# A change to a kernel

A Trainium2 kernel in raw Bass. Each change is traced through the code before it is run; then its result is given, and at the end why.

## The inputs

From the reference program:

~~~python
kernel_name = 'mk_flamingo_gated_d1_seqx_r8_f01f62'
~~~

The reference program's inputs, by name, type and shape:

~~~text
x: float32 [4, 256, 256]
fside_BxS2xS2_0: float32 [4, 256, 256]
ctx_1024: float32 [4, 256, 128]
g_xattn: float32 [1]
g_ffn: float32 [1]
L0_ffn_expert_wealth: float32 [8]
L0_ffn_conf_W: float32 [8, 256]
L0_ffn_conf_b: float32 [8]
L0_ffn_base_gate: float32 [256, 896]
L0_ffn_base_up: float32 [256, 896]
L0_ffn_base_down: float32 [896, 256]
L0_ffn_gate_A: float32 [8, 256, 64]
L0_ffn_gate_B: float32 [8, 64, 896]
L0_ffn_up_A: float32 [8, 256, 64]
L0_ffn_up_B: float32 [8, 64, 896]
L0_ffn_down_A: float32 [8, 896, 64]
L0_ffn_down_B: float32 [8, 64, 256]
~~~

## The kernel

This version passes the check below. Parts that the changes do not touch are left out, as marked.

~~~python
from contextlib import ExitStack
import concourse.bass as bass
from concourse import mybir
ALU = mybir.AluOpType
ACT = mybir.ActivationFunctionType
F32 = mybir.dt.float32
F32R = mybir.dt.float32r
I32 = mybir.dt.int32
U32 = mybir.dt.uint32
BF16 = mybir.dt.bfloat16
AX_X = mybir.AxisListType.X
P = 128
EPS = 1e-6
LN_EPS = 1e-5
QMAX = 127.0
ROUND = 1.5 * 2.0 ** 23
BIG = 3.0e38
GE = 2
def pair_tiles(pairs, groups):
    return (pairs + groups * (P - 1)) // P
def products_of(m):
    def split_product(outs, hi, lo, whi, wlo, first, last):
        n = len(outs)
        for i in range(n):
            m.matmul(outs[i], hi, whi[i], start=first, stop=False, skip_group_check=True)
        for i in range(n):
            m.matmul(outs[i], hi, wlo[i], start=False, stop=False, skip_group_check=True)
        for i in range(n):
            ins = m.matmul(outs[i], lo, whi[i], start=False, stop=last, skip_group_check=True)
        return ins
    return split_product
def build(nc, x, fside, ctxw, g_xattn, g_ffn, wealth, conf_W, conf_b,
          base_gate, base_up, base_down, gate_A, gate_B, up_A, up_B, down_A, down_B, xn, gun, yg, out):
    NB, S, H = x.shape
    I2 = ctxw.shape[2]
    E, _, R = gate_A.shape
    I = base_gate.shape[1]
    ER = E * R
    SCALING = 16.0 / 64.0
    TB = S // P
    NT = NB * TB
    HC, EC, IC = H // P, ER // P, I // P
    IH = I // 2
    K = 2
    NG = K * NT
    PAIRS = NG * P
    G = E // GE
    GR = GE * R
    PT = pair_tiles(PAIRS, G)
    assert yg.shape[0] == PAIRS + PT * P and GR == P and NG * P == 2 * NB * S
    assert PT % 2 == 1
    assert TB == 2 and HC == 2 and I2 == P and ER == 512 and IH <= 512 and fside.shape[1] == S
    stack = ExitStack()
    with stack:
        def sem(name):
            return stack.enter_context(nc.semaphore(name))
        def sb(name, shape, dt=F32, scope=stack):
            return scope.enter_context(nc.sbuf_tensor(name, shape, dt))
        def ps(name, shape, dt=F32, scope=stack):
            return scope.enter_context(nc.psum_tensor(name, shape, dt))
        xs_all = sb("x_resid", [P, NT, H])
        ident = sb("ident", [P, P])
        identb = sb("identb", [P, P], BF16)
        WB_hi = sb("WB_hi", [P, 2, G, I], F32R)
        WB_lo = sb("WB_lo", [P, 2, G, I], F32R)
        WA_hi = sb("WA_hi", [P, HC, 2, G, GR], F32R)
        WA_lo = sb("WA_lo", [P, HC, 2, G, GR], F32R)
        WdA_hi = sb("WdA_hi", [P, IC, G, GR], F32R)
        WdA_lo = sb("WdA_lo", [P, IC, G, GR], F32R)
        WdB_hi = sb("WdB_hi", [P, G, H], F32R)
        WdB_lo = sb("WdB_lo", [P, G, H], F32R)
        RING, RW = 4, 512
        raw = sb("raw", [P, RING, RW])
        gid = sb("gid", [1, PT], I32)
        dest = sb("dest", [P, PT], I32)
        tok = sb("tok", [P, PT], I32)
        mask = sb("mask", [P, PT, GE])
        share = sb("share", [P, K, NT])
        gates = sb("gates", [P, 2])
        base_scope = ExitStack()
        Wbase_hi = sb("Wbase_hi", [P, 2, HC, I], F32R, base_scope)
        Wbase_lo = sb("Wbase_lo", [P, 2, HC, I], F32R, base_scope)
        part1 = ExitStack()
        with part1:
            def s1(name, shape, dt=F32):
                return sb(name, shape, dt, part1)
            ones = s1("ones", [P, P])
            bst = s1("bst", [P, NT, 6])
            mv = s1("mv", [P, NT, 2])
            rstd = s1("rstd", [P, NT])
            amx = s1("amx", [P, 2, NB, HC])
            s_rs = s1("s_rs", [P, 2, NB, HC])
            tmp8 = s1("tmp8", [P, NB, HC])
            am1 = s1("am1", [P, NB, 4])
            inv1 = s1("inv1", [P, NB, 4])
            sc1 = s1("sc1", [P, NB, 4])
            amx2 = s1("amx2", [P, 2, NB])
            s_rs2 = s1("s_rs2", [P, 2, NB])
            tmp4 = s1("tmp4", [P, NB])
            am2 = s1("am2", [P, NB, 4])
            inv2 = s1("inv2", [P, NB, 4])
            sc2 = s1("sc2", [P, NB, 4])
            sc2g = s1("sc2g", [P, NB, TB])
            bst2 = s1("bst2", [P, NT, 6])
            mv2 = s1("mv2", [P, NT, 2])
            rstd2 = s1("rstd2", [P, NT])
            cW = s1("cW", [E, H])
            cWT_hi = s1("cWT_hi", [P, HC, E], F32R)
            cWT_lo = s1("cWT_lo", [P, HC, E], F32R)
            rows = s1("rows", [P, 2, E])
            gin = s1("gin", [P, 2])
            warm = s1("warm", [P, 1])
            rounder = s1("rounder", [P, 2])
            bids = s1("bids", [P, NT, E])
            eq = s1("eq", [P, NT, E])
            pick = s1("pick", [P, K, NT, E])
            pickb = s1("pickb", [P, NG, G], BF16)
            gp = s1("gp", [P, NG, G])
            par = s1("par", [P, NG])
            before = s1("before", [P, P])
# ... lines 121 to 135 left out
            attile = s1("attile", [P, NG, PT])
            attrib = s1("attrib", [P, NG, 4, PT], BF16)
            sorted_ = s1("sorted", [P, 4, PT])
            destf = s1("destf", [P, PT])
            past = s1("past", [1, PT, G])
            gidf = s1("gidf", [1, PT])
            best = s1("best", [P, 2, NT])
            key = s1("key", [P, NT])
            down = s1("down", [P, E])
            dif = s1("dif", [P, NT])
            quant = ExitStack()
            with quant:
                q1 = sb("q1", [P, 4, NB, H], F32, quant)
                q2 = sb("q2", [P, NB, 4, I2], F32, quant)
                q1i = sb("q1i", [P, 2, 4, H], BF16, quant)
                q1T = sb("q1T", [P, 2, 2, HC, S], BF16, quant)
                q2i = q1i[:, :, 0:2, :].rearrange("p r i (a q) -> p r (i a) q", a=2)
                q2T = q1T[:, :, :, 0, :]
                hq = sb("hq", [P, 2, TB, S], F32, quant)
                wrow = sb("wrow", [P, 2, S], F32, quant)
                diag = sb("diag", [P, 4, P], F32, quant)
            quant = ExitStack()
            with quant:
                sb("x2_rows", [P, 2, NB, H], F32, quant)
                x2T_hi = sb("x2T_hi", [P, NB, HC, S], F32R, quant)
                x2T_lo = sb("x2T_lo", [P, NB, HC, S], F32R, quant)
                brow = sb("brow", [P, 2, 2, I], F32, quant)
                early = ExitStack()
                with early:
                    confT = sb("confT", [E, NB, S], F32, early)
                atrow = sb("atrow", [P, NG, P], BF16, quant)
        part2 = ExitStack()
        with part2:
            def s2(name, shape, dt=F32):
                return sb(name, shape, dt, part2)
            xin = s2("xin", [P, H])
            xT_hi = s2("xT_hi", [P, HC, P], F32R)
            xT_lo = s2("xT_lo", [P, HC, P], F32R)
            xa = s2("xa", [P, 2, GE, R])
            xaT_hi = s2("xaT_hi", [P, 2, P], F32R)
            xaT_lo = s2("xaT_lo", [P, 2, P], F32R)
            Wd_hi = s2("Wd_hi", [P, IC, H + GR], F32R)
            Wd_lo = s2("Wd_lo", [P, IC, H + GR], F32R)
            gb = s2("gb", [P, I])
            hbuf = s2("hbuf", [P, I])
            hT_hi = s2("hT_hi", [P, IC, P], F32R)
            hT_lo = s2("hT_lo", [P, IC, P], F32R)
            zb = s2("zb", [P, GE, R])
            zT_hi = s2("zT_hi", [P, P], F32R)
            zT_lo = s2("zT_lo", [P, P], F32R)
            yb = s2("yb", [P, H])
        base_scope.close()
        bin_scope = ExitStack()
        with bin_scope:
            bin_ = sb("bin", [P, 2, 2, I], F32, bin_scope)
        part3 = ExitStack()
        with part3:
            yr = sb("yr", [P, K, NT, H], F32, part3)
        psum = ExitStack()
        with psum:
            A = [ps(f"bank{i}", [P, 512], F32, psum) for i in range(8)]
        X2 = [A[3], A[4], A[5], A[7]]
        psum = ExitStack()
        with psum:
            Ab = [ps(f"bankb{i}", [P, 1024], BF16, psum) for i in range(8)]
        psum = ExitStack()
        with psum:
            pG = ps("pG", [P, 2, 512], F32, psum)
            pU = ps("pU", [P, 2, 512], F32, psum)
            pT = ps("pT", [P, 2, 512], F32, psum)
            pY = ps("pY", [P, 512], F32, psum)
            pX = ps("pX", [P, 512], F32, psum)
        d_c, d_small = sem("d_c"), sem("d_small")
        d_x, d_w = [sem(f"d_x{b}") for b in range(NB)], [sem(f"d_w{b}") for b in range(NB)]
        d_xn = sem("d_xn")
        d_raw = [sem(f"d_raw{i}") for i in range(RING)]
        s_ident, s_identb, s_ones, s_down1 = sem("s_ident"), sem("s_identb"), sem("s_ones"), sem("s_down0")
        s_whi, s_wlo = sem("s_whi"), sem("s_wlo")
        s_stat, s_var, s_std, s_rstd, s_xn = sem("s_stat"), sem("s_var"), sem("s_std"), sem("s_rstd"), sem("s_xn")
        s_wT, s_xT1, s_cT, s_aT = sem("s_wT"), sem("s_xT1"), sem("s_cT"), sem("s_aT")
        s_wamax, s_xamax, s_camax, s_aamax = sem("s_wamax"), sem("s_xamax"), sem("s_camax"), sem("s_aamax")
        s_ratio, s_sq, s_srs = sem("s_ratio"), sem("s_sq"), sem("s_srs")
        s_diag, s_bc, s_smooth, s_am1, s_inv1 = sem("s_diag"), sem("s_bc"), sem("s_smooth"), sem("s_am1"), sem("s_inv1")
        s_scaled, s_clip, s_q1i, s_q1Tp, s_q1T = sem("s_scaled"), sem("s_clip"), sem("s_q1i"), sem("s_q1Tp"), sem("s_q1T")
        s_diagw, s_wbc, s_wrow, s_mm1, s_deq1 = sem("s_diagw"), sem("s_wbc"), sem("s_wrow"), sem("s_mm1"), sem("s_deq1")
        s_sg, s_a = sem("s_sg"), sem("s_a")
# ... lines 222 to 230 left out
        s_logit, s_sig, s_bids, s_route, s_dif, s_share = sem("s_logit"), sem("s_sig"), sem("s_bids"), sem("s_route"), sem("s_dif"), sem("s_share")
        s_zero, s_warm, s_rounder = sem("s_zero"), sem("s_warm"), sem("s_rounder")
        s_before, s_onesb, s_iota = sem("s_before"), sem("s_onesb"), sem("s_iota")
        s_before0 = sem("s_before0")
# ... lines 235 to 240 left out
        s_xT, s_xhi, s_xlo = sem("s_xT"), sem("s_xhi"), sem("s_xlo")
        s_A, s_xac, s_xaT, s_xahi, s_xalo = sem("s_A"), sem("s_xac"), sem("s_xaT"), sem("s_xahi"), sem("s_xalo")
        s_g, s_u, s_silu, s_h = sem("s_g"), sem("s_u"), sem("s_silu"), sem("s_h")
        s_hT, s_hhi, s_hlo = sem("s_hT"), sem("s_hhi"), sem("s_hlo")
# ... lines 245 to 251 left out
        def view(n):
            return raw[:, n % RING, :]
        def add(moves, hi, lo, width):
            chunks.append((moves, hi, lo, width))
        def add_rows(source, hi, lo):
            for i in range(2):
                cols = slice(i * IH, (i + 1) * IH)
                add([(view(len(chunks))[:, 0:IH], source[:, cols])], hi[:, cols], lo[:, cols], IH)
        for gu, w in enumerate((base_gate, base_up)):
            for c in range(HC):
                add_rows(w[c * P:(c + 1) * P, :], Wbase_hi[:, gu, c, :], Wbase_lo[:, gu, c, :])
        CH_BASE = len(chunks)
        for c in range(HC):
            for gu, w in enumerate((gate_A, up_A)):
                add([(view(len(chunks)).rearrange("p (e r) -> p e r", e=E), w[:, c * P:(c + 1) * P, :].rearrange("e h r -> h e r"))],
                    WA_hi[:, c, gu].rearrange("p g r -> p (g r)"), WA_lo[:, c, gu].rearrange("p g r -> p (g r)"), ER)
        CH_A = len(chunks)
        for gu, w in enumerate((gate_B, up_B)):
            for g in range(G):
                add_rows(w[GE * g:GE * (g + 1)].rearrange("e r i -> (e r) i"), WB_hi[:, gu, g, :], WB_lo[:, gu, g, :])
        CH_B = len(chunks)
        for c in range(IC):
            add([(view(len(chunks)).rearrange("p (e r) -> p e r", e=E), down_A[:, c * P:(c + 1) * P, :].rearrange("e i r -> i e r"))],
                WdA_hi[:, c].rearrange("p g r -> p (g r)"), WdA_lo[:, c].rearrange("p g r -> p (g r)"), ER)
        CH_DA = len(chunks)
# ... lines 277 to 279 left out
        CH_1 = len(chunks)
        for c0 in range(0, IC, 2):
            c1 = min(c0 + 2, IC)
            w = (c1 - c0) * H
            add([(view(len(chunks))[:, 0:w].rearrange("p (c h) -> p c h", h=H),
                  base_down[c0 * P:c1 * P, :].rearrange("(c p) h -> p c h", p=P))],
                Wd_hi[:, c0:c1, 0:H], Wd_lo[:, c0:c1, 0:H], w)
        NCH = len(chunks)
# ... lines 288 to 290 left out
        PRE = NT - 2
        def results(b, k):
            g0 = (k * NT + TB * b) * P
            return yg[g0:g0 + TB * P, :].rearrange("(t p) h -> p t h", p=P)
        def factors_bank(b, w):
            return A[4] if b == 0 and w == 1 else A[b]
# ... lines 297 to 340 left out
            def split_lo(n):
                _, hi, lo, width = chunks[n]
                src = raw[:, n % RING, 0:width]
                if n >= CH_1:
                    src = src.rearrange("p (c h) -> p c h", h=H)
                pool.wait_ge(s_whi, n + 1)
                g.tensor_tensor(lo, src, hi, ALU.subtract).then_inc(s_wlo, 1)
            lo_done = [0]
            def lo(count):
                for _ in range(count):
                    split_lo(lo_done[0])
                    lo_done[0] += 1
            def spread(n, factors):
                return (diag[:, 0:n, :], ident[:, :].unsqueeze(1).to_broadcast([P, n, P]), factors.unsqueeze(2).to_broadcast([P, n, P]),
                        ALU.mult)
# ... lines 356 to 392 left out
            def gather(j):
                if j:
                    pool.wait_ge(s_xT, j)
                g.indirect_dma_start(out=xin[:, :], out_offset=None, in_=xn,
                                     in_offset=bass.IndirectOffsetOnAxis(ap=tok[:, j:j + 1], axis=0)).then_inc(d_xin, 16)
            def gather_base(j):
                if j >= 3:
                    pool.wait_ge(s_gadd, j - 1)
                    pool.wait_ge(s_uadd, j - 1)
                g.indirect_dma_start(out=bin_[:, j % 2].rearrange("p a i -> p (a i)"), out_offset=None, in_=gun,
                                     in_offset=bass.IndirectOffsetOnAxis(ap=tok[:, j:j + 1], axis=0)).then_inc(d_bin[j % 2], 16)
            def scatter(j):
                pool.wait_ge(s_yc, j + 1)
                g.indirect_dma_start(out=yg, out_offset=bass.IndirectOffsetOnAxis(ap=dest[:, j:j + 1], axis=0),
                                     in_=yb[:, :], in_offset=None).then_inc(d_y, 16)
# ... lines 408 to 432 left out
        def _(act):
# ... lines 434 to 445 left out
            def split(count, end=CH_1):
                for _ in range(count):
                    if done[0] >= end:
                        break
                    n = done[0]
                    _, hi, _, width = chunks[n]
                    src = raw[:, n % RING, 0:width]
                    if n >= CH_1:
                        src = src.rearrange("p (c h) -> p c h", h=H)
                    act.wait_ge(d_raw[n % RING], landed[n])
                    a.copy(hi, src).then_inc(s_whi, 1)
                    done[0] += 1
# ... lines 458 to 464 left out
            def integers(b, clip, read, made, to, frm):
                act.wait_ge(clip, b + 1)
                if b >= 2:
                    act.wait_ge(read, b - 1)
                a.activation(to, frm, ACT.Identity, bias=rounder[:, 1:2]).then_inc(made, 1)
            def row_copy(b, made, used, copied):
                act.wait_ge(made, b + 1)
                if b >= 2:
                    act.wait_ge(used, b - 1)
                a.copy(wrow[:, b % 2, :], A[6 + b % 2][:, 0:S]).then_inc(copied, 1)
            act.wait_ge(s_rounder, 2)
            a.activation(warm[:, :], ones[:, 0:1], ACT.Silu).then_inc(s_warm, 1)
            for step in range(NB + 2):
                if step < NB:
# ... lines 479 to 491 left out
            for b in range(NB):
                act.wait_ge(s_deq1, b + 1)
                a.activation(hq[:, b % 2, :, 0:I2], hq[:, b % 2, :, 0:I2], ACT.Silu).then_inc(s_sg, 1)
            act.wait_ge(d_small, 80)
            a.activation(gates[:, :], gin[:, :], ACT.Tanh).then_inc(s_gate, 1)
            split(3)
            act.wait_ge(s_ratio2, 1)
# ... lines 499 to 517 left out
            def x2_hi(b):
                act.wait_ge(s_x2Tp, b + 1)
                a.dma_start(xn[b * S:(b + 1) * S, :].rearrange("(t p) h -> p t h", p=P), q1[:, 0:2, b, :]).then_inc(d_xn, 16)
                a.copy(x2T_hi[:, b].rearrange("p c s -> p (c s)"), X2[b][:, :]).then_inc(s_x2hi, 1)
            act.wait_ge(s_q2i, NB)
            for b in range(NB):
# ... lines 524 to 527 left out
                split(2)
            def base_out(t):
                for gu, (made, copied, pp) in enumerate(((s_bg, s_bgc, pG), (s_bu, s_buc, pU))):
                    act.wait_ge(made, t + 1)
                    if t >= 2 and gu == 0:
                        act.wait_ge(d_bn[t % 2], 16 * (t // 2))
                    elif t == 0 and gu == 0:
                        act.wait_ge(s_x1, NB)
                    a.copy(brow[:, t % 2, gu].rearrange("p (a i) -> p a i", a=2), pp[:, :, 0:IH]).then_inc(copied, 1)
                act.wait_ge(s_bgc, t + 1)
                act.wait_ge(s_buc, t + 1)
                a.dma_start(gun[t * P:(t + 1) * P, :], brow[:, t % 2].rearrange("p a i -> p (a i)")).then_inc(d_bn[t % 2], 16)
            x2_hi(NB - 1)
            base_out(0)
            for b in range(NB):
                act.wait_ge(s_confT, b + 1)
# ... lines 544 to 546 left out
            split(2)
            base_out(1)
            split(2)
            base_out(2)
            act.wait_ge(s_dif, 1)
            a.activation(share[:, 0, :], dif[:, :], ACT.Sigmoid).then_inc(s_share, 1)
            a.activation(share[:, 1, :], dif[:, :], ACT.Sigmoid, scale=-1.0).then_inc(s_share, 1)
            for t in range(3, PRE):
                split(3)
                base_out(t)
            split(CH_1)
            act.wait_ge(s_plan, 1)
            act.wait_ge(d_xn, 16 * NB)
            act.wait_ge(s_share, 3)
            def x_hi(j):
                act.wait_ge(s_xT, j + 1)
                if not (isinstance(j, int) and j == 0):
                    act.wait_ge(s_A, j)
                if isinstance(j, int) and j == 1:
                    act.wait_ge(s_direct, 1)
                a.copy(xT_hi[:, :, :].rearrange("p c q -> p (c q)"), pX[:, 0:H]).then_inc(s_xhi, 1)
            def xa_hi(j, first=False):
                act.wait_ge(s_xaT, j + 1)
                if not first:
                    act.wait_ge(s_u, j)
                a.copy(xaT_hi[:, :, :].rearrange("p a q -> p (a q)"), pX[:, H:H + 2 * P]).then_inc(s_xahi, 1)
            def group(j):
                src = gid[0:1, j:j + 1] if isinstance(j, int) else gid[0:1, bass.ds(j, 1)]
                return act.value_load(src, min_val=0, max_val=G - 1)
            def down_A_group(j, i, g):
                if isinstance(j, int) and j == 0:
                    act.wait_ge(s_wlo, CH_DA)
                else:
                    act.wait_ge(s_down, j)
                to, w = ((Wd_hi, WdA_hi), (Wd_lo, WdA_lo))[i]
                a.copy(to[:, :, H:H + GR], w[:, :, bass.ds(g, 1), :].rearrange("p c a r -> p c (a r)")).then_inc(s_Wd, 1)
            def silu(j):
                act.wait_ge(s_gadd, j + 1)
                a.activation(gb[:, :], gb[:, :], ACT.Silu).then_inc(s_silu, 1)
            def h_hi(j, first=False):
                act.wait_ge(s_hT, j + 1)
                if not first:
                    act.wait_ge(s_down, j)
                a.copy(hT_hi[:, :, :].rearrange("p c q -> p (c q)"),
                       pT[:, :, :].rearrange("p a q -> p (a q)")[:, 0:I]).then_inc(s_hhi, 1)
            def z_hi(j, first=False):
                act.wait_ge(s_zT, j + 1)
                if not first:
                    act.wait_ge(s_y, j)
                a.copy(zT_hi[:, :], pX[:, 0:P]).then_inc(s_zhi, 1)
            def tile(j, back=True, back2=True, back3=True, last=False):
                if back:
                    g = group(j - 1)
                    h_hi(j - 1, not back2)
                if back2:
                    z_hi(j - 2, not back3)
                if back:
                    down_A_group(j - 1, 0, g)
                    down_A_group(j - 1, 1, g)
                if not last:
                    x_hi(j + 1)
                silu(j)
                if not last:
                    xa_hi(j + 1)
            x_hi(0)
            base_out(PRE)
            xa_hi(0, first=True)
            for t in range(PRE + 1, NT):
                base_out(t)
            for i in range(2):
                act.wait_ge(d_bn[i], 16 * NT // 2)
            split(NCH - CH_1, NCH)
            tile(0, back=False, back2=False)
            tile(1, back2=False)
            tile(2, back3=False)
            with act.Fori(3, PT - 1) as j:
                tile(j)
            tile(PT - 1, last=True)
            g = group(PT - 1)
            h_hi(PT - 1)
            z_hi(PT - 2)
            down_A_group(PT - 1, 0, g)
            down_A_group(PT - 1, 1, g)
            z_hi(PT - 1)
            for t in range(NT):
                act.wait_ge(d_rows[t // TB], 16 * K)
                a.activation(yr[:, 1, t, :], yr[:, 1, t, :], ACT.Copy, scale=share[:, 1, t:t + 1]).then_inc(s_second, 1)
        @block.vector
        def _(dve):
            v = nc.vector
            chains = [0]
            s_chain = sem("s_chain")
            def link(ins):
                ins.then_inc(s_chain, 1)
                chains[0] += 1
                dve.wait_ge(s_chain, chains[0])
            for t in range(NT):
                dve.wait_ge(d_x[t // TB], 16)
                v.bn_stats(bst[:, t, :], xs_all[:, t, :]).then_inc(s_stat, 1)
            for t in range(NT):
                dve.wait_ge(s_stat, t + 1)
                ins = v.bn_aggr(mv[:, t, :], bst[:, t, :])
            link(ins)
            v.tensor_scalar(mv[:, :, 1], mv[:, :, 1], LN_EPS, None, ALU.add).then_inc(s_var, 1)
            for b in range(NB):
                dve.wait_ge(s_wT, b + 1)
                v.tensor_reduce(amx[:, 1, b, :], A[4 + b][:, :].rearrange("p (c s) -> p c s", c=HC), AX_X, ALU.max,
                                apply_absolute_value=True).then_inc(s_wamax, 1)
            dve.wait_ge(s_std, 1)
            v.reciprocal(rstd[:, :], rstd[:, :]).then_inc(s_rstd, 1)
            dve.wait_ge(s_rstd, 1)
            for t in range(NT):
                v.tensor_scalar(q1[:, t % TB, t // TB, :], xs_all[:, t, :], mv[:, t, 0:1], rstd[:, t:t + 1],
                                ALU.subtract, ALU.mult).then_inc(s_xn, 1)
            for b in range(NB):
                dve.wait_ge(s_xT1, b + 1)
                v.tensor_reduce(amx[:, 0, b, :], A[b][:, :].rearrange("p (c s) -> p c s", c=HC), AX_X, ALU.max,
                                apply_absolute_value=True).then_inc(s_xamax, 1)
            dve.wait_ge(s_xamax, NB)
            dve.wait_ge(s_wamax, NB)
# ... lines 667 to 671 left out
            for b in range(NB):
                dve.wait_ge(s_cT, b // 2 + 1)
                v.tensor_reduce(amx2[:, 1, b:b + 1], A[6 + b // 2][:, (b % 2) * S:(b % 2 + 1) * S], AX_X, ALU.max,
                                apply_absolute_value=True).then_inc(s_camax, 1)
            dve.wait_ge(s_sq, 1)
            v.tensor_scalar(s_rs[:, 1], s_rs[:, 1], EPS, None, ALU.max).then_inc(s_srs, 1)
# ... lines 678 to 680 left out
            def smooth(b):
                dve.wait_ge(s_xn, NT)
                dve.wait_ge(d_w[b], 16)
                for w in range(2):
                    dve.wait_ge(s_bc, 2 * b + 1 + w if b == 0 else 2 * b + 2)
                    qv = q1[:, 2 * w:2 * w + 2, b, :]
                    v.tensor_tensor(qv, qv, factors_bank(b, w)[:, w * H:(w + 1) * H].unsqueeze(1).to_broadcast([P, 2, H]), ALU.mult).then_inc(s_smooth, 1)
                dve.wait_ge(s_smooth, 2 * b + 2)
                v.tensor_reduce(am1[:, b, :], q1[:, :, b, :], AX_X, ALU.max, apply_absolute_value=True).then_inc(s_am1, 1)
                dve.wait_ge(s_am1, b + 1)
                scales(am1[:, b, :], inv1[:, b, :], sc1[:, b, :], s_inv1, b)
            def scales(am, inv, sc, s_inv, b):
                link(v.tensor_scalar(am, am, EPS, None, ALU.max))
                v.tensor_scalar(sc, am, 1.0 / QMAX, None, ALU.mult)
                link(v.reciprocal(inv, am))
                v.tensor_scalar(inv, inv, QMAX, None, ALU.mult).then_inc(s_inv, 1)
            def clip1(b):
                dve.wait_ge(s_scaled, 4 * b + 4)
                qf = q1[:, :, b, :]
                v.tensor_scalar(qf, qf, ROUND + QMAX, ROUND - QMAX, ALU.min, ALU.max).then_inc(s_clip, 1)
            def q1T_copy(b):
                dve.wait_ge(s_q1Tp, b + 1)
                if b >= 2:
                    dve.wait_ge(s_mm1, b - 1)
                v.tensor_copy(q1T[:, b % 2].rearrange("p a c s -> p (a c s)"), Ab[b % 2][:, :]).then_inc(s_q1T, 1)
            def deq1(b):
                dve.wait_ge(s_mm1, b + 1)
                dve.wait_ge(s_wrow, b + 1)
                if b >= 2:
                    dve.wait_ge(s_a, b - 1)
                for j in range(TB):
                    ins = v.scalar_tensor_tensor(out=hq[:, b % 2, j, :], in0=A[4 + b % 2][:, j * S:(j + 1) * S],
                                                 scalar=sc1[:, b, j:j + 1], in1=wrow[:, b % 2, :], op0=ALU.mult, op1=ALU.mult)
                ins.then_inc(s_deq1, 1)
# ... lines 715 to 723 left out
            for b in range(NB):
                dve.wait_ge(s_aT, b + 1)
                ins = v.tensor_reduce(amx2[:, 0, b:b + 1], A[b][:, 0:S], AX_X, ALU.max, apply_absolute_value=True)
            link(ins)
            dve.wait_ge(s_camax, NB)
# ... lines 729 to 734 left out
            def smooth2(b):
                dve.wait_ge(s_bc2, b + 1)
                dve.wait_ge(d_c, 16 * NB)
                link(v.tensor_tensor(q2[:, b].rearrange("p (w j) q -> p w j q", w=2), q2[:, b].rearrange("p (w j) q -> p w j q", w=2),
                                     A[b][:, 0:2 * I2].rearrange("p (w q) -> p w q", w=2).unsqueeze(2).to_broadcast([P, 2, 2, I2]),
                                     ALU.mult))
                link(v.tensor_reduce(am2[:, b, :], q2[:, b], AX_X, ALU.max, apply_absolute_value=True))
                scales(am2[:, b, :], inv2[:, b, :], sc2[:, b, :], s_inv2, b)
                dve.wait_ge(s_inv2, b + 1)
                v.tensor_scalar(sc2g[:, b, :], sc2[:, b, 0:2], gates[:, 0:1], None, ALU.mult).then_inc(s_sc2g, 1)
            dve.wait_ge(s_a, NB)
            dve.wait_ge(s_gate, 1)
            def clip2(b):
                dve.wait_ge(s_scaled2, 4 * b + 4)
                qf = q2[:, b].rearrange("p i h -> p (i h)")
                v.tensor_scalar(qf, qf, ROUND + QMAX, ROUND - QMAX, ALU.min, ALU.max).then_inc(s_clip2, 1)
            def x1_norm(b):
                dve.wait_ge(s_std2, b + 1)
                rs = rstd2[:, TB * b:TB * (b + 1)]
                link(v.reciprocal(rs, rs))
                for t in range(TB * b, TB * (b + 1)):
                    v.tensor_scalar(q1[:, t % TB, t // TB, :], xs_all[:, t, :], mv2[:, t, 0:1], rstd2[:, t:t + 1],
                                    ALU.subtract, ALU.mult).then_inc(s_x2, 1)
            def x2_lo(b):
                dve.wait_ge(s_x2hi, b + 1)
                v.tensor_tensor(x2T_lo[:, b].rearrange("p c s -> p (c s)"), X2[b][:, :],
                                x2T_hi[:, b].rearrange("p c s -> p (c s)"), ALU.subtract).then_inc(s_x2lo, 1)
# ... lines 762 to 797 left out
            def row(r):
                return rows[:, r, :].unsqueeze(1).to_broadcast([P, NT, E])
            def per_tile(ap):
                return ap.unsqueeze(2).to_broadcast([P, NT, E])
# ... lines 802 to 829 left out
            CNT = NG * G
            def floor_of(out_, in_, plus):
                link(v.tensor_scalar(out_, in_, 1.0 / P, plus - 0.5 + 0.5 / P, ALU.mult, ALU.add))
                link(v.tensor_scalar(out_, out_, ROUND, ROUND, ALU.add, ALU.subtract))
# ... lines 834 to 870 left out
            dve.wait_ge(s_share, 2)
            v.tensor_scalar(share[:, :, :], share[:, :, :], gates[:, 1:2], None, ALU.mult).then_inc(s_share, 1)
            dve.wait_ge(s_plan, 1)
            dve.wait_ge(s_share, 3)
            dve.wait_ge(d_xn, 16 * NB)
            def x_lo(j):
                dve.wait_ge(s_xhi, j + 1)
                v.tensor_tensor(xT_lo[:, :, :].rearrange("p c q -> p (c q)"), pX[:, 0:H],
                                xT_hi[:, :, :].rearrange("p c q -> p (c q)"), ALU.subtract).then_inc(s_xlo, 1)
            def mask_of(j, a):
                m_ = mask[:, j, :] if isinstance(j, int) else mask[:, bass.ds(j, 1), :].rearrange("p a e -> p (a e)")
                if a == 1:
                    return m_.unsqueeze(2).to_broadcast([P, GE, R])
                return m_.unsqueeze(1).unsqueeze(3).to_broadcast([P, a, GE, R])
            def xa_mask(j, first=False):
                dve.wait_ge(s_A, j + 1)
                if not first:
                    dve.wait_ge(s_xaT, j)
                v.tensor_tensor(xa[:, :, :, :], pX[:, H:2 * H].rearrange("p (a e r) -> p a e r", a=2, e=GE), mask_of(j, 2),
                                ALU.mult).then_inc(s_xac, 1)
            def z_mask(j, first=False):
                dve.wait_ge(s_down, j + 1)
                if not first:
                    dve.wait_ge(s_zT, j)
                v.tensor_tensor(zb[:, :, :], pY[:, H:H + GR].rearrange("p (e r) -> p e r", e=GE), mask_of(j, 1),
                                ALU.mult).then_inc(s_zc, 1)
            def xa_lo(j):
                dve.wait_ge(s_xahi, j + 1)
                v.tensor_tensor(xaT_lo[:, :, :].rearrange("p a q -> p (a q)"), pX[:, H:H + 2 * P],
                                xaT_hi[:, :, :].rearrange("p a q -> p (a q)"), ALU.subtract).then_inc(s_xalo, 1)
            def halves(ap):
                return ap.rearrange("p (a i) -> p a i", a=2)
            def g_add(j, slot, first=False):
                dve.wait_ge(s_g, j + 1)
                if first:
                    v.tensor_copy(halves(gb[:, :]), pG[:, :, 0:IH]).then_inc(s_gadd, 1)
                    return
                dve.wait_ge(d_bin[slot], 8 * j + (0, 8)[slot])
                dve.wait_ge(s_h, j)
                v.tensor_tensor(halves(gb[:, :]), pG[:, :, 0:IH], halves(bin_[:, slot, 0, :]), ALU.add).then_inc(s_gadd, 1)
            def u_add(j, slot, first=False):
                dve.wait_ge(s_u, j + 1)
                if first:
                    v.tensor_copy(halves(hbuf[:, :]), pU[:, :, 0:IH]).then_inc(s_uadd, 1)
                    return
                dve.wait_ge(s_hT, j)
                v.tensor_tensor(halves(hbuf[:, :]), pU[:, :, 0:IH], halves(bin_[:, slot, 1, :]), ALU.add).then_inc(s_uadd, 1)
            def h_mul(j):
                dve.wait_ge(s_silu, j + 1)
                dve.wait_ge(s_uadd, j + 1)
                v.tensor_tensor(hbuf[:, :], hbuf[:, :], gb[:, :], ALU.mult).then_inc(s_h, 1)
            def h_lo(j):
                dve.wait_ge(s_hhi, j + 1)
                v.tensor_tensor(hT_lo[:, :, :].rearrange("p c q -> p (c q)"),
                                pT[:, :, :].rearrange("p a q -> p (a q)")[:, 0:I],
                                hT_hi[:, :, :].rearrange("p c q -> p (c q)"), ALU.subtract).then_inc(s_hlo, 1)
            def z_lo(j):
                dve.wait_ge(s_zhi, j + 1)
                v.tensor_tensor(zT_lo[:, :], pX[:, 0:P], zT_hi[:, :], ALU.subtract).then_inc(s_zlo, 1)
            def y_copy(j, first=False):
                dve.wait_ge(s_y, j + 1)
                if not first:
                    dve.wait_ge(d_y, 16 * j)
                v.tensor_copy(yb[:, :], pY[:, 0:H]).then_inc(s_yc, 1)
            def tile(j, slot, back=True, back2=True, back3=True, last=False):
                if back2:
                    z_lo(j - 2)
                if back:
                    h_lo(j - 1)
                if back2:
                    y_copy(j - 2, not back3)
                g_add(j, slot, not back)
                if not last:
                    x_lo(j + 1)
                u_add(j, slot, not back)
                h_mul(j)
                if not last:
                    xa_mask(j + 1)
                    xa_lo(j + 1)
                if back:
                    z_mask(j - 1, not back2)
            x_lo(0)
            xa_mask(0, True)
            xa_lo(0)
            for i in range(2):
                dve.wait_ge(d_bn[i], 16 * NT // 2)
            tile(0, 0, back=False, back2=False)
            tile(1, 1, back2=False)
            tile(2, 0, back3=False)
            tile(3, 1)
            with dve.Fori(4, PT - 2, 2) as j:
                tile(j, 0)
                tile(j + 1, 1)
            tile(PT - 1, (PT - 1) % 2, last=True)
            z_lo(PT - 2)
            h_lo(PT - 1)
            y_copy(PT - 2)
            z_mask(PT - 1)
            z_lo(PT - 1)
            y_copy(PT - 1)
            for b in range(NB):
                dve.wait_ge(d_rows[b], 16 * K)
                for t in range(TB * b, TB * (b + 1)):
                    v.scalar_tensor_tensor(out=xs_all[:, t, :], in0=yr[:, 0, t, :], scalar=share[:, 0, t:t + 1],
                                           in1=xs_all[:, t, :], op0=ALU.mult, op1=ALU.add).then_inc(s_out1, 1)
                if b % 2:
                    dve.wait_ge(s_out1, TB * (b + 1))
                    dve.wait_ge(s_second, TB * (b + 1))
                    bt = slice(TB * b, TB * (b + 1))
                    v.tensor_tensor(xs_all[:, bt, :], xs_all[:, bt, :], yr[:, 1, bt, :], ALU.add).then_inc(s_sum[b], 1)
        @block.tensor
        def _(pe):
            m = nc.tensor
            pe.wait_ge(s_ident, 1)
            pe.wait_ge(s_identb, 1)
            pe.wait_ge(s_ones, 1)
            for b in range(NB):
                pe.wait_ge(d_w[b], 16)
                for c in range(HC):
                    for j in range(TB):
                        ins = m.transpose(A[4 + b][:, c * S + j * P:c * S + (j + 1) * P], q1[:, 2 + j, b, c * P:(c + 1) * P], ident[:, :])
                ins.then_inc(s_wT, 1)
            for b in range(NB):
                pe.wait_ge(s_xn, TB * (b + 1))
                for c in range(HC):
                    for j in range(TB):
                        ins = m.transpose(A[b][:, c * S + j * P:c * S + (j + 1) * P], q1[:, j, b, c * P:(c + 1) * P], ident[:, :])
                ins.then_inc(s_xT1, 1)
# ... lines 999 to 1006 left out
            for b in range(NB):
                for w in range(2):
                    pe.wait_ge(s_diag, 2 * b + w + 1)
                    m.matmul(factors_bank(b, w)[:, w * H:(w + 1) * H], ones[:, :], diag[:, 2 * w:2 * w + 2, :].rearrange("p a q -> p (a q)"),
                             start=True, stop=True).then_inc(s_bc, 1)
            pe.wait_ge(s_camax, NB)
            def products1(b):
                pe.wait_ge(s_q1T, b + 1)
                if b >= 2:
                    pe.wait_ge(s_deq1, b - 1)
                for j in range(TB):
                    for c in range(HC):
                        ins = m.matmul(A[4 + b % 2][:, j * S:(j + 1) * S], q1T[:, b % 2, 0, c, j * P:(j + 1) * P],
                                       q1T[:, b % 2, 1, c, :], start=(c == 0), stop=(c == HC - 1))
                ins.then_inc(s_mm1, 1)
            for b in range(NB):
# ... lines 1023 to 1034 left out
                if b >= 2:
                    pe.wait_ge(s_wrow, b - 1)
                m.matmul(A[6 + b % 2][:, 0:S], ones[:, :], diag[:, 0:2, :].rearrange("p a q -> p (a q)"), start=True, stop=True).then_inc(s_wbc, 1)
            products1(NB - 1)
            pe.wait_ge(s_wrow, NB)
# ... lines 1040 to 1045 left out
            for b in range(NB):
                pe.wait_ge(s_diag2, b + 1)
                m.matmul(A[b][:, 0:2 * I2], ones[:, :], diag[:, 0:2, :].rearrange("p a q -> p (a q)"), start=True, stop=True).then_inc(s_bc2, 1)
            def products2(b):
                pe.wait_ge(s_q2T, b + 1)
                if b >= 2:
                    pe.wait_ge(s_deq2, b - 1)
                for j in range(TB):
                    ins = m.matmul(A[4 + b % 2][:, j * H:(j + 1) * H], q2T[:, b % 2, 0, j * P:(j + 1) * P], q2T[:, b % 2, 1, :],
                                   start=True, stop=True)
                ins.then_inc(s_mm2, 1)
            for b in range(NB):
# ... lines 1058 to 1066 left out
                if b >= 2:
                    pe.wait_ge(s_crow, b - 1)
                m.matmul(A[6 + b % 2][:, 0:S], ones[:, :], diag[:, 0:2, :].rearrange("p a q -> p (a q)"), start=True, stop=True).then_inc(s_cbc, 1)
            products2(NB - 1)
            pe.wait_ge(d_small, 80)
# ... lines 1072 to 1076 left out
            def logits(b):
                if b >= 2:
                    pe.wait_ge(s_confTc, b - 1)
                else:
                    pe.wait_ge(s_cWT, 1)
                for c in range(HC):
                    ins = split_product([A[6 - b % 2][0:E, 0:S]], cWT_hi[:, c, :], cWT_lo[:, c, :],
                                        [x2T_hi[:, b, c, :]], [x2T_lo[:, b, c, :]], c == 0, c == HC - 1)
                ins.then_inc(s_confT, 1)
            def x2_T(b):
                if b == 3:
                    pe.wait_ge(s_crow, NB)
                elif b >= 1:
                    pe.wait_ge(s_deq2, NB - 2 + b)
                pe.wait_ge(s_x2, TB * (b + 1))
                for c in range(HC):
                    for j in range(TB):
                        ins = m.transpose(X2[b][:, c * S + j * P:c * S + (j + 1) * P], q1[:, j, b, c * P:(c + 1) * P], ident[:, :])
                ins.then_inc(s_x2Tp, 1)
            def base_product(gu, c, x_hi, x_lo, last):
                pp = (pG, pU)[gu]
                return split_product([pp[:, i, 0:IH] for i in range(2)], x_hi, x_lo,
                                     [Wbase_hi[:, gu, c, i * IH:(i + 1) * IH] for i in range(2)],
                                     [Wbase_lo[:, gu, c, i * IH:(i + 1) * IH] for i in range(2)], c == 0, last)
            def base(t):
                b, q = t // TB, slice((t % TB) * P, (t % TB + 1) * P)
                for gu, (made, copied) in enumerate(((s_bg, s_bgc), (s_bu, s_buc))):
                    if t >= 1:
                        pe.wait_ge(copied, t)
                    for c in range(HC):
                        if t == 0:
                            pe.wait_ge(s_wlo, 2 * (gu * HC + c + 1))
                        ins = base_product(gu, c, x2T_hi[:, b, c, q], x2T_lo[:, b, c, q], c == HC - 1)
                    ins.then_inc(made, 1)
            for b in range(NB):
# ... lines 1112 to 1128 left out
            CNT = NG * G
            pf = pickb[:, :, :].rearrange("p g e -> p (g e)")
            m.matmul(A[7][:, 0:CNT], beforeb[:, :], pf, start=True, stop=True)
            for d in range(1, NG):
                m.matmul(A[7][:, d * G:CNT], onesb[:, :], pf[:, 0:CNT - d * G], start=False, stop=True, skip_group_check=True)
            for g in range(NG):
                ins = m.matmul(A[7][:, CNT:CNT + G], onesb[:, :], pickb[:, g, :], start=False, stop=(g == NG - 1), skip_group_check=True)
            ins.then_inc(s_rank, 1)
            base(2)
# ... lines 1138 to 1143 left out
            ins.then_inc(s_sorted, 1)
            for t in range(4, PRE):
                base(t)
            pe.wait_ge(s_plan, 1)
            def group(j):
                src = gid[0:1, j:j + 1] if isinstance(j, int) else gid[0:1, bass.ds(j, 1)]
                return pe.value_load(src, min_val=0, max_val=G - 1)
            def x_T(j, first=False):
                pe.wait_ge(d_xin, 16 * (j + 1))
                for c in range(HC):
                    ins = m.transpose(pX[:, c * P:(c + 1) * P], xin[:, c * P:(c + 1) * P], ident[:, :])
                ins.then_inc(s_xT, 1)
            def project_A(j, e, first=False):
                pe.wait_ge(s_xlo, j + 1)
                for c in range(HC):
                    wsl = [w[:, c, :, bass.ds(e, 1), :].rearrange("p a g r -> p a (g r)") for w in (WA_hi, WA_lo)]
                    ins = split_product([pX[:, H:2 * H].rearrange("p (a r) -> p a r", a=2)], xT_hi[:, c, :], xT_lo[:, c, :],
                                        [wsl[0]], [wsl[1]], c == 0, c == HC - 1)
                ins.then_inc(s_A, 1)
            def xa_T(j):
                pe.wait_ge(s_xac, j + 1)
                for gu in range(2):
                    ins = m.transpose(pX[:, H + gu * P:H + (gu + 1) * P], xa[:, gu].rearrange("p e r -> p (e r)"), ident[:, :])
                ins.then_inc(s_xaT, 1)
            def expand_B(j, gu, halves_, e, first=False):
                if halves_[0] == 0:
                    if gu == 0:
                        pe.wait_ge(s_xalo, j + 1)
                    if first:
                        pe.wait_ge(s_wlo, CH_B)
                    else:
                        pe.wait_ge((s_gadd, s_uadd)[gu], j)
                pp = (pG, pU)[gu]
                for i in halves_:
                    wsl = [w[:, gu, bass.ds(e, 1), i * IH:(i + 1) * IH].rearrange("p a w -> p (a w)") for w in (WB_hi, WB_lo)]
                    ins = split_product([pp[:, i, 0:IH]], xaT_hi[:, gu, :], xaT_lo[:, gu, :], [wsl[0]], [wsl[1]], not first, True)
                if i == 1:
                    ins.then_inc((s_g, s_u)[gu], 1)
            def h_T(j, first=False):
                pe.wait_ge(s_h, j + 1)
                if not first:
                    pe.wait_ge(s_hlo, j)
                for c in range(IC):
                    ins = m.transpose(pT[:, c // 4, (c % 4) * P:(c % 4 + 1) * P], hbuf[:, c * P:(c + 1) * P], ident[:, :])
                ins.then_inc(s_hT, 1)
            def down_products(j, chunks_, first=False):
                if chunks_[0] == 0:
                    pe.wait_ge(s_hlo, j + 1)
                    pe.wait_ge(s_Wd, 2 * (j + 1))
                    if first:
                        pe.wait_ge(s_wlo, NCH)
                    else:
                        pe.wait_ge(s_yc, j)
                        pe.wait_ge(s_zc, j)
                for c in chunks_:
                    ins = split_product([pY[:, 0:H + GR]], hT_hi[:, c, :], hT_lo[:, c, :],
                                        [Wd_hi[:, c, :]], [Wd_lo[:, c, :]], c == 0, c == IC - 1)
                if c == IC - 1:
                    ins.then_inc(s_down, 1)
            def z_T(j):
                pe.wait_ge(s_zc, j + 1)
                m.transpose(pX[:, 0:P], zb[:, :, :].rearrange("p e r -> p (e r)"), ident[:, :]).then_inc(s_zT, 1)
            def down_B_products(j, e):
                pe.wait_ge(s_zlo, j + 1)
                wsl = [w[:, bass.ds(e, 1), :].rearrange("p a w -> p (a w)") for w in (WdB_hi, WdB_lo)]
                split_product([pY[:, 0:H]], zT_hi[:, :], zT_lo[:, :], [wsl[0]], [wsl[1]], False, True).then_inc(s_y, 1)
            def tile(j, back=True, back2=True, last=False):
                e = group(j)
                expand_B(j, 0, (0,), e, not back)
                if back2:
                    z_T(j - 2)
                expand_B(j, 0, (1,), e, not back)
                expand_B(j, 1, (0,), e, not back)
                if back2:
                    down_B_products(j - 2, group(j - 2))
                expand_B(j, 1, (1,), e, not back)
                if not last:
                    x_T(j + 1)
                if back:
                    down_products(j - 1, range(0, 3), not back2)
                if not last:
                    project_A(j + 1, group(j + 1))
                if back:
                    down_products(j - 1, range(3, IC - 1), not back2)
                if not last:
                    xa_T(j + 1)
                if back:
                    down_products(j - 1, range(IC - 1, IC), not back2)
                h_T(j, not back)
            x_T(0)
            base(PRE)
            pe.wait_ge(s_wlo, CH_A)
            project_A(0, group(0))
            base(PRE + 1)
            xa_T(0)
            for gu, copied in enumerate((s_bgc, s_buc)):
                pe.wait_ge(copied, NT)
                for c in range(HC):
                    ins = base_product(gu, c, xT_hi[:, c, :], xT_lo[:, c, :], False)
            ins.then_inc(s_direct, 1)
            tile(0, back=False, back2=False)
            tile(1, back2=False)
            tile(2)
            tile(3)
            with pe.Fori(4, PT - 2, 2) as j:
                tile(j)
                tile(j + 1)
            tile(PT - 1, last=True)
            z_T(PT - 2)
            down_B_products(PT - 2, group(PT - 2))
            down_products(PT - 1, range(IC))
            z_T(PT - 1)
            down_B_products(PT - 1, group(PT - 1))
_INS = ['x', 'fside_BxS2xS2_0', 'ctx_1024', 'g_xattn', 'g_ffn', 'L0_ffn_expert_wealth', 'L0_ffn_conf_W', 'L0_ffn_conf_b',
        'L0_ffn_base_gate', 'L0_ffn_base_up', 'L0_ffn_base_down', 'L0_ffn_gate_A', 'L0_ffn_gate_B', 'L0_ffn_up_A',
        'L0_ffn_up_B', 'L0_ffn_down_A', 'L0_ffn_down_B']
def kernel(**inputs):
    import numpy as _np
    import concourse.bacc as _bacc
    from concourse import mybir as _mybir
    from concourse.bass_utils import run_bass_kernel_spmd as _run
    nc = _bacc.Bacc("TRN2", target_bir_lowering=False, num_devices=1)
    arrays, args = {}, []
    for name in _INS:
        a = _np.ascontiguousarray(inputs[name])
        arrays[f"in_{name}_dram"] = a
        args.append(nc.dram_tensor(f"in_{name}_dram", a.shape, _mybir.dt.from_np(a.dtype), kind="ExternalInput").ap())
    shape = inputs['x'].shape
    tokens, pairs = shape[0] * shape[1], 2 * shape[0] * shape[1]
    tiles = pair_tiles(pairs, inputs['L0_ffn_gate_A'].shape[0] // GE)
    for name, rows, cols in (("normed", tokens, shape[2]), ("base_products", tokens, 2 * inputs['L0_ffn_base_gate'].shape[1]),
                             ("results", pairs + 128 * tiles, shape[2])):
        args.append(nc.dram_tensor(name, [rows, cols], _mybir.dt.float32, kind="Internal").ap())
    args.append(nc.dram_tensor("out_0_dram", shape, _mybir.dt.from_np(_np.dtype('float32')), kind="ExternalOutput").ap())
    build(nc, *args)
    r = _run(nc, [arrays], core_ids=[0])
    return r.results[0]["out_0_dram"]
~~~

## The check

Each version is built for the chip and then run in the instruction-level simulator with its race detector on. The run must end, and the outputs must be finite and agree with the reference within bounds. A version can fail by a data race, a semaphore race, a deadlock, NaN or inf, wrong values, a read of memory that it has not written, or a refusal by the build. The simulator fills memory that was never written with NaN and refuses most reads of bytes that still belong to an earlier tile.

## Change 1, to the kernel above

~~~diff
--- before.py
+++ after.py
@@ -76,6 +76,7 @@
         tok = sb("tok", [P, PT], I32)
         mask = sb("mask", [P, PT, GE])
         share = sb("share", [P, K, NT])
+        warm2 = sb("warm2", [P, 1])
         gates = sb("gates", [P, 2])
         base_scope = ExitStack()
         Wbase_hi = sb("Wbase_hi", [P, 2, HC, I], F32R, base_scope)
@@ -174,10 +175,10 @@
             xa = s2("xa", [P, 2, GE, R])
             xaT_hi = s2("xaT_hi", [P, 2, P], F32R)
             xaT_lo = s2("xaT_lo", [P, 2, P], F32R)
+            gb = s2("gb", [P, I])
+            hbuf = s2("hbuf", [P, I])
             Wd_hi = s2("Wd_hi", [P, IC, H + GR], F32R)
             Wd_lo = s2("Wd_lo", [P, IC, H + GR], F32R)
-            gb = s2("gb", [P, I])
-            hbuf = s2("hbuf", [P, I])
             hT_hi = s2("hT_hi", [P, IC, P], F32R)
             hT_lo = s2("hT_lo", [P, IC, P], F32R)
             zb = s2("zb", [P, GE, R])
@@ -609,14 +610,16 @@
                 if not last:
                     xa_hi(j + 1)
             x_hi(0)
-            base_out(PRE)
+            for t in range(PRE, NT):
+                base_out(t)
             xa_hi(0, first=True)
-            for t in range(PRE + 1, NT):
-                base_out(t)
+            a.activation(warm2[:, :], gates[:, 0:1], ACT.Silu).then_inc(s_warm, 1)
+            x_hi(1)
+            silu(0)
+            xa_hi(1)
             for i in range(2):
                 act.wait_ge(d_bn[i], 16 * NT // 2)
             split(NCH - CH_1, NCH)
-            tile(0, back=False, back2=False)
             tile(1, back2=False)
             tile(2, back3=False)
             with act.Fori(3, PT - 1) as j:
@@ -952,9 +955,14 @@
             x_lo(0)
             xa_mask(0, True)
             xa_lo(0)
+            x_lo(1)
+            g_add(0, 0, True)
+            xa_mask(1)
+            u_add(0, 0, True)
+            h_mul(0)
+            xa_lo(1)
             for i in range(2):
                 dve.wait_ge(d_bn[i], 16 * NT // 2)
-            tile(0, 0, back=False, back2=False)
             tile(1, 1, back2=False)
             tile(2, 0, back3=False)
             tile(3, 1)
@@ -1207,29 +1215,28 @@
                 pe.wait_ge(s_zlo, j + 1)
                 wsl = [w[:, bass.ds(e, 1), :].rearrange("p a w -> p (a w)") for w in (WdB_hi, WdB_lo)]
                 split_product([pY[:, 0:H]], zT_hi[:, :], zT_lo[:, :], [wsl[0]], [wsl[1]], False, True).then_inc(s_y, 1)
-            def tile(j, back=True, back2=True, last=False):
+            def tile(j, back2=True, last=False):
                 e = group(j)
-                expand_B(j, 0, (0,), e, not back)
+                expand_B(j, 0, (0,), e)
                 if back2:
                     z_T(j - 2)
-                expand_B(j, 0, (1,), e, not back)
-                expand_B(j, 1, (0,), e, not back)
+                expand_B(j, 0, (1,), e)
+                expand_B(j, 1, (0,), e)
                 if back2:
                     down_B_products(j - 2, group(j - 2))
-                expand_B(j, 1, (1,), e, not back)
+                expand_B(j, 1, (1,), e)
+                if not back2:
+                    h_T(0, True)
                 if not last:
                     x_T(j + 1)
-                if back:
-                    down_products(j - 1, range(0, 3), not back2)
+                down_products(j - 1, range(0, 3), not back2)
                 if not last:
                     project_A(j + 1, group(j + 1))
-                if back:
-                    down_products(j - 1, range(3, IC - 1), not back2)
+                down_products(j - 1, range(3, IC - 1), not back2)
                 if not last:
                     xa_T(j + 1)
-                if back:
-                    down_products(j - 1, range(IC - 1, IC), not back2)
-                h_T(j, not back)
+                down_products(j - 1, range(IC - 1, IC), not back2)
+                h_T(j)
             x_T(0)
             base(PRE)
             pe.wait_ge(s_wlo, CH_A)
@@ -1240,8 +1247,14 @@
                 pe.wait_ge(copied, NT)
                 for c in range(HC):
                     ins = base_product(gu, c, xT_hi[:, c, :], xT_lo[:, c, :], False)
+                if gu == 0:
+                    x_T(1)
             ins.then_inc(s_direct, 1)
-            tile(0, back=False, back2=False)
+            e = group(0)
+            expand_B(0, 0, (0, 1), e, True)
+            project_A(1, group(1))
+            expand_B(0, 1, (0, 1), e, True)
+            xa_T(1)
             tile(1, back2=False)
             tile(2)
             tile(3)
~~~

### Trace

1. The diff, hunk by hunk.
 - `warm2`, [P,1] F32, 4 bytes per partition, is added to the outer scope.
 - `gb` and `hbuf` move ahead of `Wd_hi`/`Wd_lo` in `part2`.
 - ACT: all `base_out` calls precede `xa_hi(0)`. A Silu into `warm2` increments `s_warm`. `x_hi(1)`, `silu(0)`, `xa_hi(1)` come before the `d_bn` waits, and `tile(0)` goes.
 - DVE: tile 0 is unrolled ahead of the `d_bn` waits, with `x_lo(1)` before `g_add(0)`.
 - PE `tile`: `back` goes, and `h_T(0, True)` moves into tile 1.
 - PE prologue: `x_T(1)` goes between the two direct base products. Then come `expand_B(0,0)`, `project_A(1)`, `expand_B(0,1)`, `xa_T(1)`. The bank touched is `pX`, besides `pG` and `pU`.

2. Does the new place of `gb`/`hbuf` overlay live data? Six 1024-byte tensors precede them (`xin`, `xT_hi`, `xT_lo`, `xa`, `xaT_hi`, `xaT_lo`; `xa` is 2·2·64·4 = 1024), so `gb` starts 6144 bytes into `part2`. Since IH ≤ 512, I ≤ 1024, and `hbuf` ends at or below 14336. `brow` lies above `part1` plus `x2_rows` and both `x2T` tensors. With NB = 4 (`X2` has four banks) these are 8192 bytes each, so `brow` starts beyond 24576. The DVE writes before its `d_bn` waits therefore miss `brow`. Bytes of `q1` read by the `xn` DMAs are covered by `dve.wait_ge(d_xn, 16 * NB)`. Base products reading `x2T` precede `s_g` in PE's in-order stream. `Wd` may reach `brow`, but `split(NCH - CH_1, NCH)` still follows ACT's `d_bn` waits.

3. Is the Silu into `warm2` legal and ordered? It reads `gates`, written by an earlier ACT Tanh. ACT has passed `act.wait_ge(s_share, 3)`, and the third increment comes from a DVE instruction that itself reads `gates`. `warm2` has no reader. `s_warm` becomes 2; no consumer of it is printed, and a `wait_ge` for 1 would remain true.

4. Is there a cycle? PE `x_T(1)` needs `d_xin` 32; `gather(1)` needs `s_xT` 1, which `x_T(0)` gives. The pool's call order is partly left out. `expand_B(0,0)` needs `s_xalo` 1, from `xa_hi(0)` then `xa_lo(0)`. ACT reaches `xa_hi(0)` after `base_out(NT-1)`, whose products PE has already issued. `project_A(1)` needs `s_xlo` 2: ACT's `x_hi(1)` needs `s_xT` 2, `s_A` 1, `s_direct` 1, all issued earlier. `g_add(0)` needs `s_g` 1; `xa_mask(1)` needs `s_A` 2 and `s_xaT` 1; `u_add(0)` needs `s_u` 1; `xa_T(1)` needs `s_xac` 2. Each is produced before its waiter. In tile 1, `expand_B(1,·)` needs `s_xalo` 2, `s_gadd` 1 and `s_uadd` 1. `h_T(0, True)` then needs `s_h` 1 and feeds `h_hi(0)`, `h_lo(0)`. The printed chain advances, and later tiles keep their counts.

5. Are `xT_hi`/`xT_lo` overwritten early? The gu = 1 direct product still reads tile 0's values after `x_T(1)`, but that transpose writes only `pX`. `x_hi(1)` keeps `act.wait_ge(s_direct, 1)`, and `x_lo(1)` waits for `s_xhi` 2. `ins` in the outer function is not changed by the call to `x_T`, so `s_direct` marks the last gu = 1 matmul.

6. Does `x_T(1)` overwrite `pX[:, 0:H]` before its readers finish? Those are `x_hi(0)` and `x_lo(0)`. PE passed `pe.wait_ge(s_xlo, 1)` inside `project_A(0)`. The columns themselves are free.

7. Who else may be in that bank? `pX` is [P,512] F32, 2048 bytes, one bank. After `xa_T(0)`, the remaining tile 0 readers are ACT's `xa_hi(0)` and DVE's `xa_lo(0)`, both on `pX[:, H:H + 2 * P]`. Formerly `x_T(1)` came after `expand_B(0,0,(0,))`, with `pe.wait_ge(s_xalo, j + 1)` at 1, so both were finished. That wait now comes after `x_T(1)`.

8. Does another wait supply the order? Before `x_T(1)` PE has `pe.wait_ge(s_bgc, NT)`. Increment NT of `s_bgc` is the gate copy in ACT's `base_out(NT-1)`. On ACT the up copy, the `gun` DMA issue and only then `xa_hi(0)` follow. The other wait is `d_xin` 32; `gather(1)`'s printed wait is `s_xT` 1, signalled before `xa_T(0)`. A legal schedule: `s_bgc` reaches NT, PE runs the gu = 0 products and `x_T(1)`, while ACT is delayed in its up copy and then starts `xa_hi(0)`. PE writes columns 0:256 as ACT reads 256:512 of the same bank on the same partitions. The same holds for `xa_lo(0)`.

9. Do disjoint columns excuse it? The Trainium skill's PSUM page says that two engines accessing one bank and quadrant at once collide even at disjoint columns, and that nothing arbitrates; it asks for guarding by bank. The kernel guards this way: `factors_bank` gives b = 0 a second bank, and for b ≥ 1 `smooth` waits for `2 * b + 2`, both matmuls, before reading.

10. Could the gu = 0 products cover the time? They are 12 matmuls, likely long enough for the up copy and both reads. That is timing, not order, so a schedule-based detector might miss the overlap.

11. Is there a second pair? ACT's `x_hi(1)` reads `pX` after `s_xT` 2, `s_A` 1 and `s_direct` 1. None of these implies `s_xalo` 1, so DVE's `xa_lo(0)` may still be reading the bank; read against read also collides by the same page. `project_A(1)` is clean: `s_xlo` 2 comes from `x_lo(1)`, behind `xa_lo(0)` on DVE.

12. Weighing: memory, semaphores and progress close on the printed lines. The surviving fault is `pX` used by PE through `x_T(1)` with no order against `xa_hi(0)` and `xa_lo(0)`, joined by `x_hi(1)` against `xa_lo(0)`. The forecast is an unordered PSUM bank conflict, reported as a data race; the residual chance of a pass rests on the base products separating the accesses in time.

Verdict before the run: it fails with a data race (chance of passing: 27 in 100).

### Result

The version failed with a data race.

~~~text
PsumBankConflict: PSUM bank conflict (core 0): Activation READ(pX) and the earlier PE WRITE(pX) both use PSUM bank 7, partitions 0-31, and nothing orders them: the earlier instruction is PE instruction #454 and engine Activation is only synchronized with PE instructions through #440.
Prior Instruction I-2425 :  PE Matmult out=[dt.float32@pX_set+128:[[512, 128], [1, 128]]] in=[dt.float32@ident_set:[[128, 128], [1, 128]], dt.float32@xin_set+128:[[256, 128], [1, 128]]] start_tensor_calc=True stop_tensor_calc=True is_transpose=True tile_size=(128, 128) tile_position=(0, 0)  update:S[s_xT]++1
Current Instruction I-892 : ACT TensorCopy wait:S[s_xaT]>=1 out=[dt.float32r@xaT_hi_set:[[256, 128], [1, 256]]] in=[dt.float32@pX_set+256:[[512, 128], [1, 256]]]  update:S[s_xahi]++1
  Fil
~~~

## Trying a fix

Steps 7 and 8 found this pair: I-2425 is `x_T(1)`, writing `pX` from column 128; I-892 is `xa_hi(0)`, reading from column 256 in bank 7. ACT's knowledge stops at PE #440, before #454. `x_T(1)` must wait for `s_xalo` 1, which also cures step 11's pair.

~~~diff
--- before.py
+++ after.py
@@ -1249,4 +1249,5 @@
                     ins = base_product(gu, c, xT_hi[:, c, :], xT_lo[:, c, :], False)
                 if gu == 0:
+                    pe.wait_ge(s_xalo, 1)
                     x_T(1)
             ins.then_inc(s_direct, 1)
~~~

`s_xalo` 1 follows `xa_lo(0)`, itself behind `xa_hi(0)`, so both reads end before PE reuses the bank; `x_hi(1)` inherits that order through `s_xT` 2. No cycle appears: `xa_T(0)` and every `base` product are issued before the wait. Later `pX` uses keep their `s_xlo`, `s_xac` and `s_xalo` waits. The left-out pool waits, especially around `bin_` over `Wbase_hi`, remain the main risk. Chance of passing: 86 in 100.

The patched version passed the check.

The pass confirms that no access to `pX` is left unordered for the checker; the patched version was not run on a chip. The wait cures the fault and orders `xa_lo(0)` before `x_hi(1)` too. It gives up the overlap of `xa_hi(0)` and `xa_lo(0)` with `x_T(1)`, and also with the gu = 1 direct products, which write only `pU` and did not need the wait. The rest of the change stays.

## Why change 1 failed

The message names the conflict by bank and partitions, for two accesses at disjoint columns. The Trainium skill's PSUM page gives the rule: within one bank and quadrant, disjoint columns still collide, without arbitration. Before the change, the `s_xalo` wait in `expand_B(0, 0, (0,), ...)` stood ahead of `x_T(1)` in PE's stream and protected both reads. A chip whose accesses overlapped would raise the error and could return wrong data; that run was not made.

The trace in hindsight. The forecast of a data race was right. Steps 7 and 8 decided it, and they hold. The recounts hold: six 1024-byte tensors make 6144, three 8192-byte ones make 24576, and gu = 0 gives 12 matmuls.

The doubt in step 10 is settled: the checker objects to missing order, so the time covered by those matmuls did not hide the fault. The message also names the write of `x_T(1)` as the earlier access, so in that run the matmuls did not cover `xa_hi(0)`, contrary to step 10's estimate.

Step 11's second pair, `x_hi(1)` against `xa_lo(0)`, is not named by the message and was not run separately. The patched version lacks it, since its `s_xT` 2 follows `s_xalo` 1.

Step 4's Pool order rests on left-out lines; the patched version's pass shows that these did not stop the run.

To carry over. When a PSUM access is hoisted ahead of other work on its engine, list the waits it used to follow and check every access, read or write, that another engine makes to the same bank and quadrant, not only to the same columns.
